# A change to a kernel

A Trainium2 kernel in raw Bass. Each change is traced through the code before it is run; then its result is given, and at the end why.

## The inputs

The reference program's inputs, by name, type and shape:

~~~text
L0_attn_x: float32 [16, 256, 128]
L0_attn_w_qkv: float32 [384, 128]
L0_attn_b_qkv: float32 [384]
L0_attn_w_proj: float32 [128, 128]
L0_attn_b_proj: float32 [128]
L0_attn_pos_independent: float32 [32, 2]
L0_ffn_Wqkv: float32 [6, 128, 3072]
L0_ffn_q_scale: float32 [6, 64]
L0_ffn_k_scale: float32 [6, 64]
L0_ffn_Wo: float32 [6, 1024, 128]
L0_ffn_ln_g: float32 [6, 128]
L0_ffn_ln_b: float32 [6, 128]
L0_ffn_W1: float32 [6, 128, 682]
L0_ffn_b1: float32 [6, 682]
L0_ffn_W2: float32 [6, 341, 128]
L0_ffn_b2: float32 [6, 128]
~~~

## The kernel

This version passes the check below. Parts that the changes do not touch are left out, as marked.

~~~python
from contextlib import ExitStack
import concourse.bass as bass
import numpy as np
from concourse import mybir
F32 = mybir.dt.float32
BF16 = mybir.dt.bfloat16
F32R = mybir.dt.float32r
ALU = mybir.AluOpType
ACT = mybir.ActivationFunctionType
AX = mybir.AxisListType.X
P = 128
B, T, D = 16, 256, 128
TQ = T // P
H = 16
# ... lines 15 to 18 left out
HD = 64
HPC = P // HD
NCH = H // HPC
L = 6
WIN = 32
FI = 341
FC = 3
# ... lines 26 to 32 left out
ORDER = [16 * a + r if r < 16 else HD // 2 + 16 * a + r - 16 for a in range(2) for r in range(32)]
C_ID, C_CAUSAL, C_LOCAL, C_COS, C_SIN, C_BLK, C_CEN, C_ONE, C_POS = 0, 128, 512, 800, 1312, 1824, 1952, 2080, 2081
C_N = C_POS + 2 * P
A_Q, A_K, A_V, A_P, A_N = 0, 512, 1024, 1152, 1280
V_BQ, V_BK, V_BV, V_BP, V_POS, V_N = 0, 4, 8, 9, 10, 11
WCH = 2 * P
W_V = NCH * WCH
# ... lines 40 to 47 stand in the diff
F_1 = F_O + NCH * P
F_G = F_1 + 2 * FC * P
F_B = F_G + 1
F_B1 = F_B + 1
F_2 = F_B1 + 2 * FC
F_B2 = F_2 + FC * P
WF_N = F_B2 + 1
def sequence_kernel(nc, x, consts, toeplitz, hope_w, hope_v, attn_w, ffn_w, out):
    with ExitStack() as ctx:
        def sb(name, shape, dt=F32):
            return ctx.enter_context(nc.sbuf_tensor(name, shape, dt))
        def sem(name):
            return ctx.enter_context(nc.semaphore(name))
        stream = sb("stream", [P, B * T])
# ... lines 62 to 65 left out
        wf = sb("wf", [P, WF_N])
# ... lines 67 to 69 left out
        mean_w = sb("mean_w", [P, P])
        eps = sb("eps", [P, 1])
        dev = sb("dev", [P, T])
        dsq = sb("dsq", [P, T])
        logv = sb("logv", [P, T])
        rstd = sb("rstd", [P, T])
        xn = sb("xn", [P, T])
        first = ExitStack()
        def sb0(name, shape, dt=F32):
            return first.enter_context(nc.sbuf_tensor(name, shape, dt))
# ... lines 80 to 97 left out
        wvh = sb("wvh", [P, NCH * P], F32R)
        wvr = sb("wvr", [P, NCH * P], F32R)
        xh = sb("xh", [P, 2, T], F32R)
        xr = sb("xr", [P, 2, T], F32R)
        cosw = sb("cosw", [P, 2 * T])
        sinw = sb("sinw", [P, 2 * T])
        sq = sb("sq", [P, 2 * T])
# ... lines 105 to 111 left out
        nb = sb("nb", [P, 2, 4])
        psum = sb("psum", [P, 2, 4])
        rec = sb("rec", [P, 2, 4])
        pp = sb("pp", [P, 2, HPC, SPAN])
# ... lines 116 to 134 stand in the diff
        SS = ctx.enter_context(nc.psum_tensor("SS", [P, 2, 512], F32))
        S0, S1 = SS[:, 0, :], SS[:, 1, :]
        ident = cst[:, C_ID:C_ID + P]
        blk = cst[:, C_BLK:C_BLK + P]
        cen = cst[:, C_CEN:C_CEN + P]
# ... lines 140 to 150 left out
        qk_done = sem("qk_done")
        v_done = sem("v_done")
        s_done = sem("s_done")
        n_done = sem("n_done")
        t_done = sem("t_done")
        pv_done = sem("pv_done")
        y_done = sem("y_done")
        cen_done = sem("cen_done")
        fvar_done = sem("fvar_done")
        b1_done = sem("b1_done")
        w1_done = sem("w1_done")
        w2_done = sem("w2_done")
# ... lines 163 to 176 left out
        v_ready = sem("v_ready")
        qkc_ready = sem("qkc_ready")
        qkx_ready = sem("qkx_ready")
        kr_ready = sem("kr_ready")
        rq_ready = sem("rq_ready")
        max_ready = sem("max_ready")
# ... lines 183 to 188 stand in the diff
        w1g_ready = sem("w1g_ready")
        b1_ready = sem("b1_ready")
        fval_ready = sem("fval_ready")
        xnew_ready = sem("xnew_ready")
# ... lines 193 to 200 left out
        vhigh_ready = sem("vhigh_ready")
        xh_ready = sem("xh_ready")
        sq_ready = sem("sq_ready")
        log2_ready = sem("log2_ready")
# ... lines 205 to 211 stand in the diff
        nh_ready = sem("nh_ready")
# ... lines 213 to 219 stand in the diff
        vlow_ready = sem("vlow_ready")
        xr_ready = sem("xr_ready")
        qks_ready = sem("qks_ready")
        qkr_ready = sem("qkr_ready")
        sc_ready = sem("sc_ready")
        nr_ready = sem("nr_ready")
        w1r_ready = sem("w1r_ready")
        fh_ready = sem("fh_ready")
# ... lines 228 to 234 left out
        wo_in = sem("wo_in")
        w1_in = sem("w1_in")
        w2_in = sem("w2_in")
        out_in = sem("out_in")
        FIRST = 1
        block = ctx.enter_context(nc.Block())
        def slot(t, n):
            return t[:, bass.ds(n * T, T)]
        SLOT_V, SLOT_Q1, SLOT_OUT, SLOT_K1, SLOT_Y, SLOT_MEAN2, SLOT_VAR2 = 0, 1, 3, 3, 4, 5, 6
        SLOT_MEAN1, SLOT_VAR1, SLOT_Q0, SLOT_K0 = 8, 9, 11, 12
        def attention0(eng, prepare, body, finish):
            prepare()
            body(0, False, True)
            with eng.Fori(1, B - 1) as b:
                body(b, True, True)
            body(B - 1, True, False)
            finish()
# ... lines 252 to 286 stand in the diff
                w = B // 4
                return sp.dma_start(stream[:, g * w * T:(g + 1) * w * T].rearrange("p (b t) -> p b t", t=T),
                                    x[g * w:(g + 1) * w].rearrange("b p t -> p b t"))
            load_x(0).then_inc(x0_in, 16)
            sp.dma_start(hv[:, :], hope_v).then_inc(hope_in, 16)
            sp.dma_start(hw[:, :], hope_w).then_inc(hope_in, 16)
            sp.dma_start(cst[:, :], consts).then_inc(consts_in, 16)
            sp.dma_start(toep[:, :], toeplitz).then_inc(toep_in, 16)
            for g in range(1, 4):
                load_x(g).then_inc(x_in, 16)
            sp.dma_start(wa[:, :], attn_w[0]).then_inc(wa_in, 16)
            sp.dma_start(wf[:, F_O:F_1], ffn_w[0, :, F_O:F_1]).then_inc(wo_in, 16)
            sp.dma_start(wf[:, F_1:F_2], ffn_w[0, :, F_1:F_2]).then_inc(w1_in, 16)
            sp.dma_start(wf[:, F_2:WF_N], ffn_w[0, :, F_2:WF_N]).then_inc(w2_in, 16)
            for l in range(1, L):
                sp.wait_ge(low_ready, l * NCH + FIRST)
                sp.wait_ge(vlow_ready, l * 2 + FIRST)
# ... lines 304 to 310 stand in the diff
                sp.wait_ge(b1_ready, l + FIRST)
                sp.dma_start(wf[:, F_1:F_2], ffn_w[l, :, F_1:F_2]).then_inc(w1_in, 16)
                sp.wait_ge(w2_done, l * B + FIRST)
                sp.wait_ge(xnew_ready, l * B + FIRST)
                sp.dma_start(wf[:, F_2:WF_N], ffn_w[l, :, F_2:WF_N]).then_inc(w2_in, 16)
            for g in range(4):
                sp.wait_ge(total_ready, g + 1 + FIRST)
                sp.dma_start(out[g * 4:(g + 1) * 4].rearrange("b p t -> p b t"),
                             skip[:, g * 4 * T:(g + 1) * 4 * T].rearrange("p (b t) -> p b t", t=T)).then_inc(out_in, 16)
            sp.wait_ge(out_in, 64)
        @block.tensor
        def _(pe):
            mm = nc.tensor.matmul
# ... lines 324 to 327 left out
            def mean(src, e):
                pe.wait_ge(log_ready, e + FIRST)
                mm(FF[:, 0:T], mean_w[:, :], src, start=True, stop=True).then_inc(mean_done, 1)
# ... lines 331 to 362 left out
            def body(b, prev, nxt):
                def scores0(h):
# ... lines 365 to 371 left out
                    if h < 8:
# ... lines 373 to 375 left out
                        ts = slice(h * S0W, (h + 1) * S0W)
# ... lines 377 to 445 left out
            def project(b, e):
                pe.wait_ge(log_ready, e + FIRST)
                pe.wait_ge(aot0_ready, b + 1 + FIRST)
                mm(FF[:, 0:T], hw[:, A_P:A_P + P], aot0[:, :], start=True, stop=True).then_inc(y0_done, 1)
            def finish():
                transposes0(B, -1, True)
                values0(B, -2)
                values0(B, -1)
                output(B - 1)
                project(B - 1, 2 * B - 1)
                pe.wait_ge(x1_ready, B + FIRST)
# ... lines 457 to 463 stand in the diff
                    if role == "first":
                        pe.wait_ge(low_ready, l * NCH + p + 1 + FIRST)
                    if p == 0:
                        pe.wait_ge(xr_ready, 2 * n + 2 + FIRST)
                    pe.wait_ge(sq_ready, G + FIRST)
# ... lines 469 to 474 left out
                    last.then_inc(qk_done, 1)
                if present(p, 2, k0, k1):
                    par = p % 2
                    pe.wait_ge(p_ready, G - 2 + FIRST)
                    pe.wait_ge(kr_ready, G - 1 + FIRST)
                    for sc in (S0, S1):
                        mm(sc[:, 0:SPAN], identb[:, :], localb[:, :], start=True, stop=False)
                    for i, sc in enumerate((S0, S1)):
                        f = HD * i
                        mm(sc[:, 0:P], qkr[f:f + HD, par, 0:P], kr[f:f + HD, par, 0:P], start=False, stop=False)
                    for i, sc in enumerate((S0, S1)):
                        f = HD * i
# ... lines 487 to 543 stand in the diff
                    pe.wait_ge(pt_ready, G - 3 + FIRST)
                    pe.wait_ge(ptp_ready, G - 3 + FIRST)
                    pe.wait_ge(aot_ready, G - 4 + FIRST)
                    if p == 4:
                        pe.wait_ge(v_ready, 4 * n + 2 + FIRST)
                    if p == 0:
                        pe.wait_ge(v_ready, 4 * n + FIRST)
# ... lines 551 to 556 left out
                    last.then_inc(pv_done, 1)
                if role == "second" and p == 6:
                    pe.wait_ge(w1_in, l * 16 + 16)
                    pe.wait_ge(rq_ready, G + FIRST)
# ... lines 561 to 564 left out
                if k0:
                    pe.wait_ge(sq_ready, G + 1 + FIRST)
                    pe.wait_ge(rq_ready, G + FIRST)
                    if role == "second" and p == 7:
                        pe.wait_ge(b1_ready, l + 1 + FIRST)
                    mm(NV[:, 0:T], blk, sq[:, T:2 * T], start=True, stop=True)
                    for t in range(TQ):
                        last = mm(NV[:, T + 2 * t:T + 2 * t + 2], sq[:, t * P:(t + 1) * P], cst[:, C_BLK:C_BLK + P:HD],
                                  start=True, stop=True)
# ... lines 574 to 580 stand in the diff
                    pe.wait_ge(fval_ready, m * FC + j + FIRST)
                for i in range(2):
                    c = (2 * j + i) * P
                    o = FF[:, i * T:(i + 1) * T]
                    mm(o, w1r[:, c:c + P], nh[:, :], start=True, stop=False)
                    mm(o, w1h[:, c:c + P], nr[:, :], start=False, stop=False)
                    last = mm(o, w1h[:, c:c + P], nh[:, :], start=False, stop=True)
                last.then_inc(w1_done, 1)
            pipeline(pe, step)
        @block.vector
        def _(dve):
# ... lines 592 to 598 stand in the diff
                dve.wait_ge(mean_done, e + 1 + FIRST)
                dve.wait_ge(ln_ready, e + FIRST)
                v.tensor_tensor(dev[:, :], src, FF[:, 0:T], ALU.subtract).then_inc(dev_ready, 1)
            def scale(dst, e):
                dve.wait_ge(rstd_ready, e + 1 + FIRST)
                v.tensor_tensor(dst, dev[:, :], rstd[:, :], ALU.mult).then_inc(ln_ready, 1)
# ... lines 605 to 607 left out
            v.memset(xs2[:, :], 0.0).then_inc(setup_ready, 1)
# ... lines 609 to 660 left out
            def pt_evac(b, h, prev):
# ... lines 662 to 664 left out
                v.tensor_copy(pt0[:, h % 2, :], (TT, QK)[h % 2][:, 0:S0W]).then_inc(pt0_ready, 1)
# ... lines 666 to 674 left out
            def add_x(b):
                dve.wait_ge(y0_done, b + 1 + FIRST)
                v.scalar_tensor_tensor(slot(skip, b), FF[:, 0:T], hv[:, V_BP:V_BP + 1], slot(stream, b),
                                       ALU.add, ALU.add).then_inc(x1_ready, 1)
            def finish():
                pt_evac(B, -1, True)
                normalise(B - 1)
                add_x(B - 1)
# ... lines 683 to 689 stand in the diff
                    for i in range(2):
                        last = v.tensor_scalar(cosw[:, i * T:(i + 1) * T], cst[:, C_COS + i * T:C_COS + (i + 1) * T],
                                               wa[:, W_SC + 2 * i:W_SC + 2 * i + 1], None, ALU.mult)
                    last.then_inc(tables_ready, 1)
                    dve.wait_ge(tables_ready, l + 1 + FIRST)
                if present(p, 3, k0, k1):
                    dve.wait_ge(p_ready, G - 2 + FIRST)
                    if present(p, 5, k0, k1):
                        dve.wait_ge(sc_ready, G - 4 + FIRST)
                    v.reciprocal(rec[:, (p - 3) % 2, :], psum[:, (p - 3) % 2, :]).then_inc(rec_ready, 1)
                if present(p, 4, k0, k1):
                    dve.wait_ge(sc_ready, G - 3 + FIRST)
                    if present(p, 6, k0, k1):
# ... lines 703 to 716 stand in the diff
                        dve.wait_ge(qkr_ready, G - 1 + FIRST)
                    qk = QK
                    v.tensor_tensor(qkc[:, p % 2, :], qk[:, :], cosw[:, :], ALU.mult).then_inc(qkc_ready, 1)
                    v.stream_shuffle(qkx[:, p % 2, :], qk[:, :], SWAP).then_inc(qkx_ready, 1)
                if present(p, 2, k0, k1):
                    par = p % 2
                    dve.wait_ge(s_done, G - 1 + FIRST)
                    dve.wait_ge(nb_ready, G - 2 + FIRST)
                    nm = S0[:, NM_AT:NM_AT + 4]
                    v.tensor_reduce(nm[:, 0:2], SS[:, :, 0:P], AX, ALU.max, negate=True)
                    v.tensor_reduce(nm[:, 2:4], SS[:, :, P:SPAN], AX, ALU.max, negate=True).then_inc(max_ready, 1)
                    dve.wait_ge(max_ready, G - 1 + FIRST)
                    dve.wait_ge(rq_ready, G - 1 + FIRST)
                    v.tensor_tensor(nb[:, par, :], nm, rq[:, par, :], ALU.mult).then_inc(nb_ready, 1)
                if present(p, 1, k0, k1):
                    par = (p - 1) % 2
                    dve.wait_ge(rn_ready, G + FIRST)
                    dve.wait_ge(qkr_ready, G + FIRST)
                    if present(p, 3, k0, k1):
                        dve.wait_ge(s_done, G - 2 + FIRST)
                        dve.wait_ge(p_ready, G - 2 + FIRST)
                    v.scalar_tensor_tensor(kr[:, par, :], NV[:, 0:T], NORM_MAX, qkr[:, par, T:2 * T],
                                           ALU.min, ALU.mult).then_inc(kr_ready, 1)
                    v.tensor_scalar(rq[:, par, :], NV[:, T:T + 4], NORM_MAX, None, ALU.min).then_inc(rq_ready, 1)
                if role == "second" and p == 7:
# ... lines 742 to 774 stand in the diff
            v.memset(xr[:, :, :].bitcast(F32), 0.0)
            v.memset(pt[:, :, :, 0, P:KB], 0.0).then_inc(clear_ready, 1)
            dve.wait_ge(clear_ready, 1 + FIRST)
            pipeline(dve, step)
            dve.wait_ge(xnew_ready, L * B + FIRST)
            for g in range(4):
                w = B * T // 4
                v.tensor_tensor(skip[:, g * w:(g + 1) * w], stream[:, g * w:(g + 1) * w], skip[:, g * w:(g + 1) * w],
                                ALU.add)\
                    .then_inc(total_ready, 1)
        @block.scalar
# ... lines 786 to 793 stand in the diff
            def squares(e):
                act.wait_ge(dev_ready, e + 1 + FIRST)
                a(dsq[:, :], dev[:, :], ACT.Square).then_inc(dsq_ready, 1)
            def deviation(e):
                act.wait_ge(var_done, e + 1 + FIRST)
                a(logv[:, :], FF[:, 0:T], ACT.Ln, bias=eps[:, 0:1]).then_inc(log_ready, 1)
                act.wait_ge(log_ready, e + 1 + FIRST)
                a(rstd[:, :], logv[:, :], ACT.Exp, scale=-0.5).then_inc(rstd_ready, 1)
            def q_evac(b, r):
                act.wait_ge(q0_done, 2 * b + r + 1 + FIRST)
                for i in range(2):
                    c = 2 * r + i
                    last = a(qh[:, c, :], YY[:, i * T:(i + 1) * T], ACT.Identity, bias=hbias[:, c:c + 1],
                             scale=HD0 ** -0.5)
# ... lines 808 to 835 left out
            def out_evac(b):
                act.wait_ge(aot0_done, b + 1 + FIRST)
                a(aot0[:, :], NV[:, 0:T], ACT.Identity, bias=hv[:, V_BV:V_BV + 1]).then_inc(aot0_ready, 1)
# ... lines 839 to 843 left out
            def split(k, c):
                ws = slice(c * WCH, (c + 1) * WCH)
                a(wh[:, ws], wa[:, ws], ACT.Copy).then_inc(high_ready, 1)
            def vsplit(k, h):
                ws = slice(h * VH, (h + 1) * VH)
                a(wvh[:, ws], wa[:, W_V + h * VH:W_V + (h + 1) * VH], ACT.Copy).then_inc(vhigh_ready, 1)
# ... lines 850 to 882 stand in the diff
                    if present(p, 4, k0, k1):
                        act.wait_ge(t_done, G - 3 + FIRST)
                        act.wait_ge(ptp_ready, G - 3 + FIRST)
                        act.wait_ge(rec_ready, G - 3 + FIRST)
                    for i in range(HPC):
                        for t, (lo, hi) in enumerate(((0, P), (P, SPAN))):
                            k = HPC * t + i
# ... lines 890 to 908 stand in the diff
                    split((l + 1) * NCH + p, p)
# ... lines 910 to 945 stand in the diff
            split(0, 0)
            vsplit(0, 0)
            vsplit(1, 1)
            shift(0, 0, slot(stream, 0))
            pipeline(act, step)
        @block.gpsimd
        def _(pool):
# ... lines 953 to 956 left out
            def split(k, c):
                ws = slice(c * WCH, (c + 1) * WCH)
                pool.wait_ge(high_ready, k + 1 + FIRST)
                g.tensor_tensor(wr[:, ws], wa[:, ws], wh[:, ws], ALU.subtract).then_inc(low_ready, 1)
            def vsplit(k, h):
                ws = slice(h * VH, (h + 1) * VH)
                pool.wait_ge(vhigh_ready, k + 1 + FIRST)
                g.tensor_tensor(wvr[:, ws], wa[:, W_V + h * VH:W_V + (h + 1) * VH], wvh[:, ws], ALU.subtract)\
                    .then_inc(vlow_ready, 1)
            def shift(m, par, src):
                pool.wait_ge(xh_ready, m + 1 + FIRST)
                g.tensor_tensor(xr[0:HD, par, :], src[0:HD, :], xh[0:HD, par, :], ALU.subtract).then_inc(xr_ready, 1)
                pool.wait_ge(xr_ready, 2 * m + 1 + FIRST)
# ... lines 970 to 976 stand in the diff
                    for i in range(2):
                        last = g.tensor_tensor(sinw[:, i * T:(i + 1) * T], cst[:, C_SIN + i * T:C_SIN + (i + 1) * T],
# ... lines 979 to 992 stand in the diff
                    pool.wait_ge(qkx_ready, G + 1 + FIRST)
                    g.tensor_tensor(qks[:, p % 2, :], qkx[:, p % 2, :], sinw[:, :], ALU.mult).then_inc(qks_ready, 1)
                if present(p, 3, k0, k1):
                    par = (p - 3) % 2
                    for i in range(HPC):
                        for t, (lo, hi) in enumerate(((0, P), (P, SPAN))):
                            k = HPC * t + i
                            last = g.tensor_scalar(pp[:, par, i, lo:hi], pp[:, par, i, lo:hi], rec[:, par, k:k + 1], 1.0,
                                                   ALU.mult, ALU.mult)
                    last.then_inc(sc_ready, 1)
                if k0:
                    par = p % 2
                    pool.wait_ge(qks_ready, G + 1 + FIRST)
                    if p >= 2 or k1:
# ... lines 1007 to 1017 stand in the diff
                if role == "second" and p == 5:
                    pool.wait_ge(w1h_ready, l + 1 + FIRST)
                    g.tensor_tensor(w1r[:, :], w1g[:, :], w1h[:, :], ALU.subtract).then_inc(w1r_ready, 1)
            pool.wait_ge(toep_in, 16)
            for h in range(8):
                ts = slice(h * S0W, (h + 1) * S0W)
                g.tensor_copy(th[:, ts], toep[:, ts]).then_inc(high0_ready, 1)
                pool.wait_ge(high0_ready, h + 1 + FIRST)
                g.tensor_tensor(tr[:, ts], toep[:, ts], th[:, ts], ALU.subtract).then_inc(bias0_ready, 1)
            pool.wait_ge(ln_ready, 2 * B + FIRST)
# ... lines 1028 to 1032 left out
def constants():
# ... lines 1034 to 1050 left out
    scale = base[None].astype(np.float64) ** ((t - T // 2) / np.float32(WIN // 2))[:, None].astype(np.float64)
    scale = np.concatenate([scale, scale], 1)
    cos, sin = np.cos(fr.astype(np.float64)), np.sin(fr.astype(np.float64))
    sign = np.where(np.arange(HD) < HD // 2, -1.0, 1.0)[None]
    for k, sc in enumerate((8.0 * scale, 1.0 / scale)):
        at = C_COS + k * T
        c[:, at:at + T] = np.tile((cos * sc).T[ORDER], (2, 1))
        at = C_SIN + k * T
        c[:, at:at + T] = np.tile((sin * sign * sc).T[ORDER], (2, 1))
# ... lines 1060 to 1078 left out
def kernel(**inputs):
# ... lines 1080 to 1089 left out
    for at, bt, k in ((A_Q, V_BQ, 0), (A_K, V_BK, 1)):
# ... lines 1091 to 1108 left out
    for i, (nm, at) in enumerate((("q", order), ("q", partner), ("k", order), ("k", partner))):
# ... lines 1110 to 1118 left out
    for j in range(FC):
        e = min(P, FI - j * P)
        for i in range(2):
            at = i * FI + j * P
# ... lines 1123 to 1141 left out
~~~

## The check

Each version is built for the chip and then run in the instruction-level simulator with its race detector on. The run must end, and the outputs must be finite and agree with the reference within bounds. A version can fail by a data race, a semaphore race, a deadlock, NaN or inf, wrong values, a read of memory that it has not written, or a refusal by the build. The simulator fills memory that was never written with NaN and refuses most reads of bytes that still belong to an earlier tile.

## Change 1, to the kernel above

~~~diff
--- before.py
+++ after.py
@@ -40,8 +40,7 @@
 W_SC = W_V + NCH * P
 WA_N = W_SC + 4
 VH = NCH * P // 2
-VSTEP = (2, 3, 4, 7)
-LATER = {p + 1: g + 1 for g, p in enumerate(VSTEP[:-1])}
+VSTEP = (0, 3, 6, 7)
 B1_AT = 2 * P + 16
 NM_AT = SPAN + 32
 F_O = 0
@@ -116,19 +115,15 @@
         pt = sb("pt", [P, 2, HPC, TQ, KB])
         vs = sb("vs", [P, TQ, NCH, HPC, HD])
         aot = sb("aot", [P, 2, NCH, T])
-        wo = sb("wo", [P, NCH * P])
         w1g = sb("w1g", [P, 2 * FC * P])
         w1h = sb("w1h", [P, 2 * FC * P], F32R)
         w1r = sb("w1r", [P, 2 * FC * P], F32R)
         b1g = sb("b1g", [P, 2 * FC])
         nh = sb("nh", [P, T], F32R)
         nr = sb("nr", [P, T], F32R)
-        xm = sb("xm", [P, 2, T])
         xs2 = sb("xs2", [P, T])
-        fval = sb("fval", [P, FC, T])
-        fgate = sb("fgate", [P, FC, T])
-        fact = sb("fact", [P, FC, T])
-        fh = sb("fh", [P, FC, T])
+        fval = sb("fval", [P, 2, FC, T])
+        fgate = sb("fgate", [P, 2, FC, T])
         def bank(name):
             return ctx.enter_context(nc.psum_tensor(name, [P, 512], F32))
         QK, YY, NV, TT, OO, FF = [bank(n) for n in ("QK", "YY", "NV", "TT", "OO", "FF")]
@@ -183,6 +178,7 @@
         nb_ready = sem("nb_ready")
         ptp_ready = sem("ptp_ready")
         rec_ready = sem("rec_ready")
+        aot_ready = sem("aot_ready")
         xm_ready = sem("xm_ready")
         xs2_ready = sem("xs2_ready")
         fxn_ready = sem("fxn_ready")
@@ -205,7 +201,6 @@
         rn_ready = sem("rn_ready")
         p_ready = sem("p_ready")
         pt_ready = sem("pt_ready")
-        aot_ready = sem("aot_ready")
         fdsq_ready = sem("fdsq_ready")
         flog_ready = sem("flog_ready")
         frstd_ready = sem("frstd_ready")
@@ -213,7 +208,6 @@
         w1h_ready = sem("w1h_ready")
         fgate_ready = sem("fgate_ready")
         fact_ready = sem("fact_ready")
-        wo_ready = sem("wo_ready")
         high0_ready = sem("high0_ready")
         bias0_ready = sem("bias0_ready")
         low_ready = sem("low_ready")
@@ -252,35 +246,42 @@
         def present(p, lag, k0, k1):
             return k0 if p >= lag else k1
         def pipeline(eng, step):
-            def sequence(l, s, par, k1, k2, role=None, more=True):
+            def sequence(l, s, par, k1=True, k2=True, k3=True, role=None, more=True):
                 if role == "first":
-                    at = (0, B - 1, B - 2, 1)
+                    at = (0, B - 1, B - 2, B - 3, 1)
                 elif role == "second":
-                    at = (1, 0, B - 1, 2)
+                    at = (1, 0, B - 1, B - 2, 2)
+                elif role == "third":
+                    at = (2, 1, 0, B - 1, 3)
                 elif role == "last":
-                    at = (B - 1, B - 2, B - 3, 0 if more else None)
+                    at = (B - 1, B - 2, B - 3, B - 4, 0 if more else None)
                 else:
-                    at = (s, s - 1, s - 2, s + 1)
+                    at = (s, s - 1, s - 2, s - 3, s + 1)
                 for p in range(NCH):
-                    step(l, l * B + s, at, p, True, k1, k2, role, par)
+                    step(l, l * B + s, at, p, True, k1, k2, k3, role, par)
             def middle(l):
-                with eng.Fori(1, B // 2 - 1) as h:
+                sequence(l, 3, 1)
+                with eng.Fori(2, B // 2 - 1) as h:
                     for par in range(2):
-                        sequence(l, 2 * h + par, par, True, True)
-                sequence(l, B - 2, 0, True, True)
-            sequence(0, 0, 0, False, False, "first")
-            sequence(0, 1, 1, True, False, "second")
+                        sequence(l, 2 * h + par, par)
+                sequence(l, B - 2, 0)
+            sequence(0, 0, 0, False, False, False, "first")
+            sequence(0, 1, 1, True, False, False, "second")
+            sequence(0, 2, 0, True, True, False, "third")
             with eng.Fori(0, L - 1) as l:
                 middle(l)
-                sequence(l, B - 1, 1, True, True, "last")
-                sequence(l + 1, 0, 0, True, True, "first")
-                sequence(l + 1, 1, 1, True, True, "second")
+                sequence(l, B - 1, 1, role="last")
+                sequence(l + 1, 0, 0, role="first")
+                sequence(l + 1, 1, 1, role="second")
+                sequence(l + 1, 2, 0, role="third")
             middle(L - 1)
-            sequence(L - 1, B - 1, 1, True, True, "last", more=False)
+            sequence(L - 1, B - 1, 1, role="last", more=False)
             for p in range(NCH):
-                step(L - 1, L * B, (None, B - 1, B - 2, None), p, False, True, True, None, 0)
-            for p in range(7):
-                step(L - 1, L * B + 1, (None, None, B - 1, None), p, False, False, True, None, 1)
+                step(L - 1, L * B, (None, B - 1, B - 2, B - 3, None), p, False, True, True, True, None, 0)
+            for p in range(NCH):
+                step(L - 1, L * B + 1, (None, None, B - 1, B - 2, None), p, False, False, True, True, None, 1)
+            for p in range(NCH - 1):
+                step(L - 1, L * B + 2, (None, None, None, B - 1, None), p, False, False, False, True, None, 0)
         @block.sync
         def _(sp):
             def load_x(g):
@@ -304,7 +305,7 @@
                 sp.wait_ge(tables_ready, l + FIRST)
                 sp.wait_ge(sinw_ready, l + FIRST)
                 sp.dma_start(wa[:, :], attn_w[l]).then_inc(wa_in, 16)
-                sp.wait_ge(wo_ready, l + FIRST)
+                sp.wait_ge(y_done, l * B + FIRST)
                 sp.dma_start(wf[:, F_O:F_1], ffn_w[l, :, F_O:F_1]).then_inc(wo_in, 16)
                 sp.wait_ge(w1g_ready, l + FIRST)
                 sp.wait_ge(b1_done, l + FIRST)
@@ -457,7 +458,7 @@
                 mean(slot(skip, B - 1), 2 * B - 1)
                 variance(2 * B - 1)
             attention0(pe, prepare, body, finish)
-            def step(l, n, at, p, k0, k1, k2, role, odd):
+            def step(l, n, at, p, k0, k1, k2, k3, role, odd):
                 G = n * NCH + p
                 if k0:
                     w, qk = p * WCH, QK
@@ -487,57 +488,68 @@
                         last = mm(sc[:, P:SPAN], qkr[f:f + HD, par, P:T], kr[f:f + HD, par, P - WIN:T],
                                   start=False, stop=True)
                     last.then_inc(s_done, 1)
-                if k1 and p == 7:
-                    pe.wait_ge(fdsq_ready, n + FIRST)
-                    mm(FF[:, T:2 * T], mean_w[:, :], dsq[:, :], start=True, stop=True).then_inc(fvar_done, 1)
                 if present(p, 4, k0, k1):
                     pe.wait_ge(sc_ready, G - 3 + FIRST)
                     pe.wait_ge(pt_ready, G - 4 + FIRST)
-                    if k0 and p in LATER:
-                        pe.wait_ge(v_ready, 4 * n + LATER[p] + FIRST)
-                    elif p == 0:
-                        pe.wait_ge(v_ready, 4 * n + FIRST)
                     for i in range(HPC):
                         for t in range(TQ):
                             k, at_key = TQ * i + t, KB * t
                             last = nc.tensor.transpose(TT[:, k * P:(k + 1) * P],
                                                        pp[:, p % 2, i, at_key:at_key + P], ident)
                     last.then_inc(t_done, 1)
-                if k2 and p == 5:
-                    pe.wait_ge(fh_ready, n - 1 + FIRST)
+                if k1 and p == 5:
+                    pe.wait_ge(xs2_ready, n + FIRST)
+                    if k2:
+                        pe.wait_ge(fval_ready, (n - 1) * FC + FIRST)
+                        pe.wait_ge(fgate_ready, (n - 1) * FC + FIRST)
+                    if k0:
+                        pe.wait_ge(v_ready, 4 * n + 2 + FIRST)
+                    mm(FF[:, 0:T], cen, xs2[:, :], start=True, stop=True).then_inc(cen_done, 1)
+                if k3 and p == 5:
+                    if role is None or role == "last":
+                        pe.wait_ge(w2_in, l * 16 + 16)
+                    pe.wait_ge(fh_ready, n - 2 + FIRST)
+                    pe.wait_ge(xnew_ready, n - 3 + FIRST)
+                    if k2:
+                        pe.wait_ge(fval_ready, (n - 1) * FC + FIRST)
+                        pe.wait_ge(fgate_ready, (n - 1) * FC + FIRST)
                     for j in range(FC):
-                        last = mm(FF[:, 0:T], wf[:, F_2 + j * P:F_2 + (j + 1) * P], fh[:, j, :],
+                        last = mm(FF[:, T:2 * T], wf[:, F_2 + j * P:F_2 + (j + 1) * P], fval[:, 1 - odd, j, :],
                                   start=(j == 0), stop=(j == FC - 1))
                     last.then_inc(w2_done, 1)
+                if k1 and p == 6:
+                    pe.wait_ge(fdsq_ready, n + FIRST)
+                    if k3:
+                        pe.wait_ge(xnew_ready, n - 2 + FIRST)
+                    mm(FF[:, T:2 * T], mean_w[:, :], dsq[:, :], start=True, stop=True).then_inc(fvar_done, 1)
                 if k2 and p < 3:
                     up(n - 2, p)
-                if k1 and p == 6:
-                    pe.wait_ge(xs2_ready, n + FIRST)
-                    pe.wait_ge(xnew_ready, n - 1 + FIRST)
-                    mm(FF[:, 0:T], cen, xs2[:, :], start=True, stop=True).then_inc(cen_done, 1)
                 if k0 and p in VSTEP:
                     g = VSTEP.index(p)
                     h, t = g // TQ, g % TQ
+                    vb = FF if p == 3 else YY
                     if role == "first":
                         pe.wait_ge(vlow_ready, l * 2 + h + 1 + FIRST)
-                    if present(p, 4, k0, k1):
-                        pe.wait_ge(pt_ready, G - 3 + FIRST)
+                    if p == 3 and k2:
+                        pe.wait_ge(fval_ready, (n - 1) * FC + FIRST)
+                        pe.wait_ge(fgate_ready, (n - 1) * FC + FIRST)
+                    if p == 6 and k1:
+                        pe.wait_ge(xs2_ready, n + FIRST)
                     pe.wait_ge(v_ready, 4 * n + g + FIRST)
                     ts, ws = slice(t * P, (t + 1) * P), slice(h * VH, (h + 1) * VH)
-                    mm(TT[:, :], xh[:, odd, ts], wvr[:, ws], start=True, stop=False)
-                    mm(TT[:, :], xr[:, odd, ts], wvh[:, ws], start=False, stop=False)
-                    mm(TT[:, :], xh[:, odd, ts], wvh[:, ws], start=False, stop=True).then_inc(v_done, 1)
-                if present(p, 5, k0, k1):
-                    c = (p - 5) % NCH
-                    pe.wait_ge(aot_ready, G - 4 + FIRST)
-                    if c == 0:
-                        if role == "first":
-                            pe.wait_ge(wo_ready, l + 1 + FIRST)
-                        if k1:
-                            pe.wait_ge(xs2_ready, n + FIRST)
-                    last = mm(YY[:, 0:T], wo[:, c * P:(c + 1) * P], aot[:, odd if p >= 5 else 1 - odd, c, :],
-                              start=(c == 0), stop=(c == NCH - 1))
-                    if c == NCH - 1:
+                    mm(vb[:, :], xh[:, odd, ts], wvr[:, ws], start=True, stop=False)
+                    mm(vb[:, :], xr[:, odd, ts], wvh[:, ws], start=False, stop=False)
+                    mm(vb[:, :], xh[:, odd, ts], wvh[:, ws], start=False, stop=True).then_inc(v_done, 1)
+                if k1 and 1 <= p <= 4:
+                    if p == 1 and role == "second":
+                        pe.wait_ge(wo_in, l * 16 + 16)
+                    if p == 1 and k0:
+                        pe.wait_ge(v_ready, 4 * n + 1 + FIRST)
+                    pe.wait_ge(aot_ready, (n - 1) * NCH + 2 * p + FIRST)
+                    for c in (2 * p - 2, 2 * p - 1):
+                        last = mm(YY[:, 0:T], wf[:, F_O + c * P:F_O + (c + 1) * P], aot[:, 1 - odd, c, :],
+                                  start=(c == 0), stop=(c == NCH - 1))
+                    if p == 4:
                         last.then_inc(y_done, 1)
                 if present(p, 4, k0, k1):
                     par, c = p % 2, (p - 4) % NCH
@@ -574,7 +586,6 @@
                     last.then_inc(n_done, 1)
                 if role == "second" and p == 7:
                     pe.wait_ge(w1r_ready, l + 1 + FIRST)
-                    pe.wait_ge(w2_in, l * 16 + 16)
             def up(m, j):
                 pe.wait_ge(nr_ready, m + 1 + FIRST)
                 if j:
@@ -592,7 +603,7 @@
             v = nc.vector
             for own in (setup_ready, casts_ready, hbias_ready, dev_ready, ln_ready, k0_ready, v0_ready,
                         max0_ready, pt0_ready, rec0_ready, ao0_ready, x1_ready, tables_ready, clear_ready, v_ready,
-                        qkc_ready, qkx_ready, kr_ready, rq_ready, max_ready, nb_ready, ptp_ready, rec_ready,
+                        qkc_ready, qkx_ready, kr_ready, rq_ready, max_ready, nb_ready, ptp_ready, rec_ready, aot_ready,
                         xm_ready, xs2_ready, fxn_ready, w1g_ready, b1_ready, fval_ready, xnew_ready, total_ready):
                 dve.sem_inc(own, FIRST)
             def centre(src, e):
@@ -683,7 +694,7 @@
                 centre(slot(skip, B - 1), 2 * B - 1)
                 scale(slot(stream, B - 1), 2 * B - 1)
             attention0(dve, prepare, body, finish)
-            def step(l, n, at, p, k0, k1, k2, role, odd):
+            def step(l, n, at, p, k0, k1, k2, k3, role, odd):
                 G = n * NCH + p
                 if role == "first" and p == 0:
                     dve.wait_ge(wa_in, l * 16 + 16)
@@ -703,14 +714,23 @@
                         dve.wait_ge(pv_done, G - 5 + FIRST)
                     v.transpose(pt[P - WIN:P, p % 2, :, 0, P:KB], pp[0:WIN, p % 2, :, P:KB]).then_inc(ptp_ready, 1)
                 if k2 and 1 <= p <= 3:
-                    value(n - 2, p - 1)
-                if k2 and p == 0:
-                    dve.wait_ge(frstd_ready, n - 1 + FIRST)
-                    v.tensor_tensor(xn[:, :], FF[:, 0:T], rstd[:, :], ALU.mult).then_inc(fxn_ready, 1)
-                if k2 and p == 6:
-                    dve.wait_ge(w2_done, n - 1 + FIRST)
-                    v.scalar_tensor_tensor(slot(stream, at[2]), FF[:, 0:T], wf[:, F_B2:F_B2 + 1], xm[:, odd, :],
-                                           ALU.add, ALU.add).then_inc(xnew_ready, 1)
+                    value(n - 2, p - 1, odd, k3)
+                if k1 and p == 5:
+                    dve.wait_ge(y_done, n + FIRST)
+                    x = slot(stream, at[1])
+                    v.tensor_tensor(x, YY[:, 0:T], x, ALU.add).then_inc(xm_ready, 1)
+                    dve.wait_ge(xm_ready, n + FIRST)
+                    v.tensor_scalar(xs2[0:HD, :], x[0:HD, :], 1.0, None, ALU.mult)
+                    v.tensor_scalar(xs2[HD:P, 1:T], x[HD:P, 0:T - 1], 1.0, None, ALU.mult).then_inc(xs2_ready, 1)
+                if k3 and p == 6:
+                    if role is None or role == "last":
+                        dve.wait_ge(w2_in, l * 16 + 16)
+                    dve.wait_ge(w2_done, n - 2 + FIRST)
+                    if k1:
+                        dve.wait_ge(fdsq_ready, n + FIRST)
+                    x = slot(stream, at[3])
+                    v.scalar_tensor_tensor(x, FF[:, T:2 * T], wf[:, F_B2:F_B2 + 1], x, ALU.add, ALU.add)\
+                        .then_inc(xnew_ready, 1)
                 if k0:
                     dve.wait_ge(qk_done, G + 1 + FIRST)
                     if p >= 2 or k1:
@@ -742,33 +762,33 @@
                     dve.wait_ge(b1_done, l + 1 + FIRST)
                     v.tensor_tensor(b1g[:, :], NV[:, B1_AT:B1_AT + 2 * FC], wf[:, F_B1:F_B1 + 2 * FC], ALU.add)\
                         .then_inc(b1_ready, 1)
-                if k1 and p == 5:
-                    dve.wait_ge(y_done, n + FIRST)
-                    x = slot(stream, at[1])
-                    v.tensor_tensor(xm[:, 1 - odd, :], YY[:, 0:T], x, ALU.add).then_inc(xm_ready, 1)
-                    v.tensor_tensor(xs2[0:HD, :], YY[0:HD, 0:T], x[0:HD, :], ALU.add)
-                    v.tensor_tensor(xs2[HD:P, 1:T], YY[HD:P, 0:T - 1], x[HD:P, 0:T - 1], ALU.add)\
-                        .then_inc(xs2_ready, 1)
+                if k1 and p == 7:
+                    dve.wait_ge(frstd_ready, n + FIRST)
+                    v.tensor_tensor(xn[:, :], FF[:, 0:T], rstd[:, :], ALU.mult).then_inc(fxn_ready, 1)
                 if k0 and p in VSTEP:
                     g = VSTEP.index(p)
                     h, t = g // TQ, g % TQ
                     dve.wait_ge(v_done, 4 * n + g + 1 + FIRST)
                     if k1:
                         dve.wait_ge(pv_done, (n - 1) * NCH + 4 * (h + 1) + FIRST)
-                    v.tensor_copy(vs[:, t, 4 * h:4 * (h + 1), :, :].rearrange("p c i e -> p (c i e)"), TT[:, :])\
+                    v.tensor_copy(vs[:, t, 4 * h:4 * (h + 1), :, :].rearrange("p c i e -> p (c i e)"), (FF if p == 3 else YY)[:, :])\
                         .then_inc(v_ready, 1)
                 if role == "second" and p == 5:
                     dve.wait_ge(w1_in, l * 16 + 16)
                     dve.wait_ge(w1r_ready, l + FIRST)
                     v.tensor_scalar(w1g[:, :], wf[:, F_1:F_G], wf[:, F_G:F_G + 1], None, ALU.mult)\
                         .then_inc(w1g_ready, 1)
-                if role == "second" and p == 7:
-                    dve.wait_ge(w2_in, l * 16 + 16)
-            def value(m, j):
+                if present(p, 4, k0, k1):
+                    c = (p - 4) % NCH
+                    dve.wait_ge(pv_done, G - 3 + FIRST)
+                    if c == 0 and k1:
+                        dve.wait_ge(y_done, n - 1 + FIRST)
+                    v.tensor_copy(aot[:, odd if p >= 4 else 1 - odd, c, :], OO[:, 0:T]).then_inc(aot_ready, 1)
+            def value(m, j, par, k3):
                 dve.wait_ge(fgate_ready, m * FC + j + 1 + FIRST)
-                if j == 0:
-                    dve.wait_ge(fh_ready, m + FIRST)
-                v.tensor_scalar(fval[:, j, :], FF[:, 0:T], b1g[:, 2 * j:2 * j + 1], None, ALU.add)\
+                if j == 0 and k3:
+                    dve.wait_ge(w2_done, m - 1 + FIRST)
+                v.tensor_scalar(fval[:, par, j, :], FF[:, 0:T], b1g[:, 2 * j:2 * j + 1], None, ALU.add)\
                     .then_inc(fval_ready, 1)
             dve.wait_ge(ln_ready, 2 * B + FIRST)
             v.memset(xh[:, :, :].bitcast(F32), 0.0)
@@ -786,8 +806,8 @@
         def _(act):
             a = nc.scalar.activation
             for own in (dsq_ready, log_ready, rstd_ready, q0_ready, p0_ready, aot0_ready, high_ready, vhigh_ready,
-                        xh_ready, sq_ready, log2_ready, rn_ready, p_ready, pt_ready, aot_ready, fdsq_ready,
-                        flog_ready, frstd_ready, nh_ready, w1h_ready, fgate_ready, fact_ready, wo_ready):
+                        xh_ready, sq_ready, log2_ready, rn_ready, p_ready, pt_ready, fdsq_ready,
+                        flog_ready, frstd_ready, nh_ready, w1h_ready, fgate_ready, fact_ready):
                 act.sem_inc(own, FIRST)
             nc.scalar.preload_act_table_set("natural_log_exp_and_others")
             act.wait_ge(setup_ready, 1 + FIRST)
@@ -850,33 +870,36 @@
             def shift(m, par, src):
                 a(xh[0:HD, par, :], src[0:HD, :], ACT.Copy)
                 a(xh[HD:P, par, 1:T], src[HD:P, 0:T - 1], ACT.Copy).then_inc(xh_ready, 1)
-            def step(l, n, at, p, k0, k1, k2, role, odd):
+            def step(l, n, at, p, k0, k1, k2, k3, role, odd):
                 G = n * NCH + p
                 if present(p, 1, k0, k1):
                     act.wait_ge(n_done, G + FIRST)
                     act.wait_ge(rn_ready, G - 1 + FIRST)
                     a(lg[:, :], NV[:, 0:T + 4], ACT.Ln).then_inc(log2_ready, 1)
+                if k1 and p == 7:
+                    act.wait_ge(fvar_done, n + FIRST)
+                    a(logv[:, :], FF[:, T:2 * T], ACT.Ln, bias=eps[:, 0:1]).then_inc(flog_ready, 1)
+                if present(p, 1, k0, k1):
                     act.wait_ge(log2_ready, G + FIRST)
                     a(NV[:, 0:T + 4], lg[:, :], ACT.Exp, scale=-0.5).then_inc(rn_ready, 1)
-                if k2 and p == 0:
-                    act.wait_ge(fxn_ready, n - 1 + FIRST)
-                    act.wait_ge(w1_done, (n - 2) * FC + FIRST)
-                    a(nh[:, :], xn[:, :], ACT.Copy).then_inc(nh_ready, 1)
-                if k0:
-                    act.wait_ge(qkx_ready, G + 1 + FIRST)
-                    act.wait_ge(n_done, G + FIRST)
-                    a(sq[:, :], QK[:, :], ACT.Square).then_inc(sq_ready, 1)
+                if k1 and p == 7:
+                    act.wait_ge(flog_ready, n + FIRST)
+                    a(rstd[:, :], logv[:, :], ACT.Exp, scale=-0.5).then_inc(frstd_ready, 1)
+                if p == 6 and k0 and at[4] is not None:
+                    if k1:
+                        act.wait_ge(qk_done, n * NCH + FIRST)
+                        act.wait_ge(v_done, 4 * n + FIRST)
+                    shift(n + 1, 1 - odd, slot(stream, at[4]))
                 if present(p, 4, k0, k1):
                     act.wait_ge(t_done, G - 3 + FIRST)
                     if present(p, 6, k0, k1):
                         act.wait_ge(pv_done, G - 5 + FIRST)
                     a(pt[:, p % 2, :, :, 0:P], TT[:, :].rearrange("p (i t q) -> p i t q", i=HPC, t=TQ), ACT.Copy)\
                         .then_inc(pt_ready, 1)
-                if k1 and p == 7:
-                    act.wait_ge(fvar_done, n + FIRST)
-                    a(logv[:, :], FF[:, T:2 * T], ACT.Ln, bias=eps[:, 0:1]).then_inc(flog_ready, 1)
-                    act.wait_ge(flog_ready, n + FIRST)
-                    a(rstd[:, :], logv[:, :], ACT.Exp, scale=-0.5).then_inc(frstd_ready, 1)
+                if k0:
+                    act.wait_ge(qkx_ready, G + 1 + FIRST)
+                    act.wait_ge(n_done, G + FIRST)
+                    a(sq[:, :], QK[:, :], ACT.Square).then_inc(sq_ready, 1)
                 if present(p, 2, k0, k1):
                     par = p % 2
                     act.wait_ge(nb_ready, G - 1 + FIRST)
@@ -890,19 +913,20 @@
                             last = a(pp[:, par, i, lo:hi], SS[:, i, lo:hi], ACT.Exp, bias=nb[:, par, k:k + 1],
                                      scale=rq[:, par, k:k + 1], accum_out=psum[:, par, k:k + 1])
                     last.then_inc(p_ready, 1)
-                if k1 and p == 6:
+                if k1 and p == 5:
                     act.wait_ge(cen_done, n + FIRST)
+                    if k3:
+                        act.wait_ge(w2_done, n - 2 + FIRST)
                     a(dsq[:, :], FF[:, 0:T], ACT.Square).then_inc(fdsq_ready, 1)
+                if k1 and p == 7:
+                    act.wait_ge(fxn_ready, n + FIRST)
+                    act.wait_ge(w1_done, (n - 1) * FC + FIRST)
+                    a(nh[:, :], xn[:, :], ACT.Copy).then_inc(nh_ready, 1)
                 if k2 and p < 3:
-                    gate(n - 2, p)
-                if p == 6 and k0 and at[3] is not None:
-                    if k1:
-                        act.wait_ge(qk_done, n * NCH + FIRST)
-                        act.wait_ge(v_done, 4 * n + FIRST)
-                    shift(n + 1, 1 - odd, slot(stream, at[3]))
+                    gate(n - 2, p, odd, k3)
                 if role == "first" and not k1 and p + 1 < NCH:
                     split(p + 1, p + 1)
-                if role == "last" and at[3] is not None:
+                if role == "last" and at[4] is not None:
                     if p == 0:
                         act.wait_ge(wa_in, l * 16 + 32)
                     act.wait_ge(qk_done, G + 1 + FIRST)
@@ -910,36 +934,22 @@
                     if p in (3, 7):
                         act.wait_ge(v_done, 4 * n + 2 * (p // 4 + 1) + FIRST)
                         vsplit((l + 1) * 2 + p // 4, p // 4)
-                if role == "first" and p == 4:
-                    act.wait_ge(wo_in, l * 16 + 16)
-                    if k1:
-                        act.wait_ge(y_done, n + FIRST)
-                    a(wo[:, :], wf[:, F_O:F_1], ACT.Copy).then_inc(wo_ready, 1)
                 if role == "second" and p == 5:
                     act.wait_ge(w1g_ready, l + 1 + FIRST)
                     act.wait_ge(w1_done, (n - 1) * FC + FIRST)
                     a(w1h[:, :], w1g[:, :], ACT.Copy).then_inc(w1h_ready, 1)
                 if role == "second" and p == 7:
                     act.wait_ge(b1_ready, l + 1 + FIRST)
-                if present(p, 4, k0, k1):
-                    c = (p - 4) % NCH
-                    act.wait_ge(pv_done, G - 3 + FIRST)
-                    if c == 0 and k1:
-                        act.wait_ge(y_done, n - 1 + FIRST)
-                    a(aot[:, odd if p >= 4 else 1 - odd, c, :], OO[:, 0:T], ACT.Copy).then_inc(aot_ready, 1)
-                if k2 and p == 3:
+                if odd and k2 and p == 3:
                     nc.scalar.preload_act_table_set("gelu_and_others")
-                if k2 and p == 3:
                     act.wait_ge(fgate_ready, (n - 1) * FC + FIRST)
-                    act.wait_ge(fh_ready, n - 2 + FIRST)
-                    a(fact[:, :, :], fgate[:, :, :], ACT.Gelu).then_inc(fact_ready, 1)
-                if k2 and p == 3:
+                    a(fgate[:, :, :, :], fgate[:, :, :, :], ACT.Gelu).then_inc(fact_ready, 2)
                     nc.scalar.preload_act_table_set("natural_log_exp_and_others")
-            def gate(m, j):
+            def gate(m, j, par, k3):
                 act.wait_ge(w1_done, m * FC + j + 1 + FIRST)
-                if j == 0:
-                    act.wait_ge(fact_ready, m + FIRST)
-                a(fgate[:, j, :], FF[:, T:2 * T], ACT.Identity, bias=b1g[:, 2 * j + 1:2 * j + 2])\
+                if j == 0 and k3:
+                    act.wait_ge(fh_ready, m - 1 + FIRST)
+                a(fgate[:, par, j, :], FF[:, T:2 * T], ACT.Identity, bias=b1g[:, 2 * j + 1:2 * j + 2])\
                     .then_inc(fgate_ready, 1)
             act.wait_ge(clear_ready, 1 + FIRST)
             act.wait_ge(wa_in, 16)
@@ -970,7 +980,7 @@
                 g.tensor_tensor(xr[HD:P, par, 1:T], src[HD:P, 0:T - 1], xh[HD:P, par, 1:T], ALU.subtract)\
                     .then_inc(xr_ready, 1)
                 pool.wait_ge(xr_ready, 2 * m + 2 + FIRST)
-            def step(l, n, at, p, k0, k1, k2, role, odd):
+            def step(l, n, at, p, k0, k1, k2, k3, role, odd):
                 G = n * NCH + p
                 if role == "first" and p == 0:
                     pool.wait_ge(wa_in, l * 16 + 16)
@@ -979,14 +989,6 @@
                                                wa[:, W_SC + 2 * i + 1:W_SC + 2 * i + 2].to_broadcast([P, T]), ALU.mult)
                     last.then_inc(sinw_ready, 1)
                     pool.wait_ge(sinw_ready, l + 1 + FIRST)
-                if k2 and p == 0:
-                    pool.wait_ge(nh_ready, n - 1 + FIRST)
-                    g.tensor_tensor(nr[:, :], xn[:, :], nh[:, :], ALU.subtract).then_inc(nr_ready, 1)
-                if k2 and p == 4:
-                    pool.wait_ge(fact_ready, n - 1 + FIRST)
-                    pool.wait_ge(fval_ready, (n - 1) * FC + FIRST)
-                    pool.wait_ge(w2_done, n - 2 + FIRST)
-                    g.tensor_tensor(fh[:, :, :], fval[:, :, :], fact[:, :, :], ALU.mult).then_inc(fh_ready, 1)
                 if present(p, 3, k0, k1):
                     pool.wait_ge(rec_ready, G - 2 + FIRST)
                 if k0:
@@ -1007,11 +1009,19 @@
                         pool.wait_ge(s_done, G - 1 + FIRST)
                         pool.wait_ge(kr_ready, G - 1 + FIRST)
                     g.tensor_tensor(qkr[:, par, :], qkc[:, par, :], qks[:, par, :], ALU.add).then_inc(qkr_ready, 1)
-                if p == 6 and k0 and at[3] is not None:
-                    shift(n + 1, 1 - odd, slot(stream, at[3]))
+                if k3 and p == 4:
+                    pool.wait_ge(fact_ready, (n - 1 if odd else n - 2) + FIRST)
+                    pool.wait_ge(fval_ready, (n - 2) * FC + FIRST)
+                    g.tensor_tensor(fval[:, 1 - odd, :, :], fval[:, 1 - odd, :, :], fgate[:, 1 - odd, :, :], ALU.mult)\
+                        .then_inc(fh_ready, 1)
+                if k1 and p == 7:
+                    pool.wait_ge(nh_ready, n + FIRST)
+                    g.tensor_tensor(nr[:, :], xn[:, :], nh[:, :], ALU.subtract).then_inc(nr_ready, 1)
+                if p == 6 and k0 and at[4] is not None:
+                    shift(n + 1, 1 - odd, slot(stream, at[4]))
                 if role == "first" and not k1 and p + 1 < NCH:
                     split(p + 1, p + 1)
-                if role == "last" and at[3] is not None:
+                if role == "last" and at[4] is not None:
                     split((l + 1) * NCH + p, p)
                     if p in (3, 7):
                         vsplit((l + 1) * 2 + p // 4, p // 4)
~~~

### Trace

1. Hunks, in order.
- Constants: `VSTEP` becomes (0, 3, 6, 7) and `LATER` goes.
- Buffers: `wo`, `xm`, `fact`, `fh` go; `fval` and `fgate` gain two parity slots. `wo_ready` goes, and `aot_ready` moves to the vector engine.
- `pipeline`: a fourth stage `k3`, a role "third", five entries in `at`, and three drain steps.
- SP: the `F_O` load waits on `y_done`.
- PE: V goes to YY or FF, projection runs at p 1..4 straight from `wf`, cen and w2 run at p 5, fvar at p 6.
- DVE: `xm` is written into `stream`; xn moves to p 7, xnew uses `at[3]`, and the aot copy arrives.
- ACT: reordered; one Gelu on odd steps covers both slots and adds 2.
- Pool: `nr` at p 7, product in place in `fval`.

2. Space. Removed per partition: wo 4096, xm 2048, four 3072-byte tiles, 18432 in all. Added: two of 6144, 12288. The total shrinks by 6144 bytes.

3. Schedule. `middle` runs s=3, then h=2..6 gives s=4..13, then s=14. `at[3]` at s=3 is 0 and at s=4 is 1. Roles give B-3, B-2, B-1, B-4 for first, second, third, last, which is s-3 modulo 16 each time. Drains n=96, 97, 98 have parity 0, 1, 0, matching n. The last drain runs p 0..6 and includes w2 at 5 and xnew at 6. Every sequence 0..95 finishes.

4. YY. V at p 0 is written after `v_ready, 4 * n + g`. Can projection at p 1 overwrite it before DVE copies? `pe.wait_ge(v_ready, 4 * n + 1 + FIRST)` stops that when k0. At n=96, k0 is false, but p=0 in the pv branch waits for `v_ready, 4 * n`. The accumulation over p 1..4 stays whole because the p 3 group goes to FF. V at p 6 waits `xs2_ready, n`, and xs2 follows xm, the only reader of the projection in YY. V at p 7 waits count 4n+3. No start falls inside the open group.

5. FF, middle step n. up(n-2, j) runs at p 0..2. For j=0 it waits `nr_ready` n-1, which follows nh and xn of step n-1, the last FF read. DVE `value` waits for fgate, so the two readers do not collide. V at p 3 writes all 512 columns after fval and fgate reach (n-1)*3, the count of sequence n-2. cen at p 5 waits v_ready 4n+2.
 Can w2 write columns T:2T while ACT reads 0:T for dsq? ACT has `act.wait_ge(w2_done, n - 2 + FIRST)` before Square. DVE xnew waits `fdsq_ready, n`, and fvar waits for both fdsq and `xnew_ready, n - 2`. ACT logv waits fvar_done, then DVE xn waits frstd. The chain is serial. The start flags of w2 and fvar clear has_written bits, not data, as the PSUM page of the Trainium skill says, so the centred values in 0:T survive until p 7.

6. Counts at first trips. n=1: cen_done, fdsq, fvar, frstd, fxn, nh, nr each reach 1 and the waits ask for n=1; `w1_done` is asked for 0. n=2: up(0) waits nr 1. n=3: w2 of sequence 0 waits `fh_ready` 1, xnew asks for w2_done 1. n=98: w2_done 96, xnew 96, the final total's `L * B`.

7. Gelu on odd steps only. At n=3, slot 0 holds sequence 0 (gated at n=2) and slot 1 holds sequence 1. One activation adds 2, giving 2. Pool at n=3 asks n-1=2; at n=4 asks n-2=2 for sequence 1, slot 1. At n=97 the count is 96, and n=98 asks 96. Is any slot given Gelu twice? Slot 0 is regated at n=4 before the Gelu at n=5, slot 1 at n=5. At n=97 both are regated, at 96 and 97. Each value passes once.
 Can gate overwrite what Pool still reads? At n=4 it waits `fh_ready, m - 1` = 1, the product of sequence 0 in slot 0. `value` waits `w2_done, m - 1` = 1, the last reader of fval slot 0. Both close.

8. The increment of 2 on an engine instruction: the skill's overview speaks of compute semaphores by 1 and DMA by 16. The waits need only the even totals, and `sem_inc(own, FIRST)` shows only an increment of 1. It remains the one builder-side doubt; nothing printed refuses it.

9. aot. DVE chunk c of sequence n-1 raises the count to (n-1)*8+c+1. PE at p reads chunks 2p-2 and 2p-1 and waits (n-1)*8+2p, exact. At p 4 it needs chunk 7, copied by DVE at p 3 after pv at PE p 3. Reuse of a parity waits `y_done, n - 1` at c=0. OO is protected by `aot_ready, G - 4`.

10. vs. `pt_ready` and `v_ready, 4 * n + 2` at p 4 cover groups 0 and 1 from p 0 and 3. Their rewrite waits pv count (n-1)*8+4; groups 2 and 3 wait (n-1)*8+8, reached at PE p 3, before p 6.

11. Weights. Projection of layer l starts at role second, p 1, after `wo_in, l * 16 + 16`; SP reloads after y_done l*B, met at step lB p 4, so neither overlap nor cycle. w2 of layer l starts at step lB+3 behind `w2_in`; SP waits w2_done and xnew of l*B, both at step lB+2, where PE and DVE still use the old weights. vsplit at last, p 3 waits v_done 4n+2, reached by p 0 and 3.

12. stream in place. xm writes slot n-1 at step n p 5. Its shifts ran at step n-2; PE used xh and xr before y_done, so the reads precede. `dve.wait_ge(xm_ready, n + FIRST)` orders the same-engine read, for which the VectorE page names a semaphore as one cure. Shift at p 6 for the next layer reads a slot whose xnew ran about twelve steps before, ordered through PE and ACT waits.

13. Deadlock, p 5..7. DVE p 5 needs y_done of PE p 4. PE p 5 needs xs2, and fh from Pool p 4, which needs the Gelu of ACT p 3. ACT p 5 needs cen and w2, and its pt copy needs only transposes and earlier pv matmuls, both issued before cen. DVE p 6 needs fdsq of ACT p 5; PE fvar needs xnew, placed before DVE's wait for qk. ACT p 7 needs fvar from PE p 6; DVE xn comes after nb, which ACT needs earlier; nh then nr follow. ACT pt now precedes sq, but t_done of this step does not depend on `sq_ready` G+1 in the printed lines; lines 469 to 474 are left out.
 Role second: w1h waits w1g of DVE p 5, w1r follows, PE waits at p 7. No cycle is seen.

14. Operands. The aot copy reads PSUM on DVE; Pool's product is SBUF only; xs2 copies shift along the free dimension with equal partitions. All are legal.

15. Weighing. No fault followed through. The riskiest access is w2 into FF beside ACT's dsq read in the same bank, closed by `act.wait_ge(w2_done, n - 2 + FIRST)` and DVE's `fdsq_ready` wait. The increment of 2 is the remaining small doubt. The forecast is a pass.

Verdict before the run: it passes the check (chance of passing: 84 in 100).

### Result

The version passed the check.

## Why change 1 passed

A near version failed with a data race:

~~~text
RaceCondition: Single-core race (core 0)
READ(fgate) without proper synchronization with prior op WRITE(fgate) which is Activation instruction #7809, but this READ is only synchronized with Activation instructions through #7808.
Prior Instruction I-15628 : ACT Activation wait:S[w1_done]>=289 out=[dt.float32@fgate_set+1280:[[1536, 128], [1, 256]]] in=[dt.float32@FF_set+256:[[512, 128], [1, 256]], dt.float32@b1g_set+5:[[6, 128], [1, 1]], 1, 0] func=ActivationFunctionType.Identity  update:S[fgate_ready]++1
[cut]
~~~

From that version to this one (the hunks that bear on the fault; 10 others are left out):

~~~diff
--- before.py
+++ after.py
@@ -933,4 +943,5 @@
                 if odd and k2 and p == 3:
                     nc.scalar.preload_act_table_set("gelu_and_others")
+                    act.wait_ge(fgate_ready, (n - 1) * FC + FIRST)
                     a(fgate[:, :, :, :], fgate[:, :, :, :], ACT.Gelu).then_inc(fact_ready, 2)
                     nc.scalar.preload_act_table_set("natural_log_exp_and_others")
~~~

The weak point is the batched Gelu: at odd steps, p 3, ACT reads both slots of `fgate`, the last just written by its own `gate`. `act.wait_ge(fgate_ready, (n - 1) * FC + FIRST)` keeps it right. The kernel before the change had the same wait ahead of its Gelu.

The near version lacks it. Its message names a write at `fgate_set+1280`: slot 1 (768) plus j=2 (512). Its wait `w1_done>=289` gives m*3+j=287, so m=95, step n=97. The restored wait there asks 96*3+1=289, the value after exactly that write.

In a middle step the same pair is ordered indirectly: DVE at p 3 waits for the last gate in `value`, then raises `nb_ready`, and ACT waits for that before its Exp. At n=97 `k0` and `k1` are false, so `present(p, 2, k0, k1)` drops that path at p 3. That explains why the drain is caught.

The rule comes from the message: a same-engine read needs its producer's completion. The Trainium skill's VectorE page measures such stale reads, including a ScalarE accumulator used as the next `scale`; this exact pair on a chip was not run.

The trace in hindsight. Step 7 comes nearest the decisive place: the Gelu totals (2 at n=3, 96 at n=97) and the single Gelu per value recount correctly. It did not check the Gelu's read against the final `gate` write, and no other step cites the `fgate_ready` wait placed before that read, so the main risk was left unclosed. Step 15 ranked the FF access instead. The result settles step 8 for the build and simulator: `.then_inc(fact_ready, 2)` is accepted; for a chip it stays open beside the skill overview's "compute semaphores by 1". Step 13's doubt over left-out lines 469 to 474 is settled for the simulator: no deadlock occurred.

To carry over. When one activation is batched over tiles that the same engine has just written, look for a wait on the last write's completion, and test it in the drain steps, where indirect orderings through other engines disappear.
